# A change to a kernel

A Trainium2 kernel in raw Bass. Each change is traced through the code before it is run; then its result is given, and at the end why.

## The inputs

From the reference program:

~~~python
kernel_name = 'mk_conv_preact_d2_conv_nchw128_720ce3'
~~~

The reference program's inputs, by name, type and shape:

~~~text
x: float32 [4, 128, 128, 128]
L0_conv_ln0_g: float32 [128]
L0_conv_ln0_b: float32 [128]
L0_conv_ln1_g: float32 [128]
L0_conv_ln1_b: float32 [128]
L0_conv_ln2_g: float32 [128]
L0_conv_ln2_b: float32 [128]
L0_conv_W_out: float32 [128, 128]
L0_conv_W_whiten: float32 [128, 128]
L0_conv_W_key: float32 [512, 128]
L0_conv_W_recep: float32 [128, 128]
L0_conv_W_value: float32 [128, 512]
L1_conv_Wq: float32 [64, 128]
L1_conv_Wk: float32 [64, 128]
L1_conv_Wv: float32 [64, 128]
L1_conv_B: float32 [64, 64]
L1_conv_Wm: float32 [128, 64]
~~~

## The kernel

This version passes the check below. Parts that the changes do not touch are left out, as marked.

~~~python
from contextlib import ExitStack
import numpy as np
import concourse.bass as bass
from concourse import mybir
F32 = mybir.dt.float32
F32R = mybir.dt.float32r
ALU = mybir.AluOpType
ACT = mybir.ActivationFunctionType
C = 128
IMAGES = 4
PIXELS = 128 * 128
TILE = 512
TILES = PIXELS // TILE
ALL = IMAGES * TILES
PIECES = TILE // C
HID = 512
HJ = HID // C
IC = C // 2
PAIRS = TILES // 2
GROUP = C // 32
EPS = 1e-5
# ... lines 22 to 29 stand in the diff
assert HEAD + LOOPS * UNROLL == TILES and AHEAD * TILE == CHUNK
def piece(i):
    return slice(i * C, (i + 1) * C)
def preact_kernel(nc, x, consts, vecs, w_whiten, w_key_t, w_recep_t, w_value_t, w_out_t,
                  w_qkv_t, b_t, w_m_t, out):
    with ExitStack() as ctx:
        def sb(name, cols, dtype=F32):
            return ctx.enter_context(nc.sbuf_tensor(name, [C, cols], dtype))
        def sbs(names, cols):
            return [sb(n, cols) for n in names.split()]
        def sems(names):
            return [ctx.enter_context(nc.semaphore(n)) for n in names.split()]
        xs = sb("xs", 2 * PIXELS)
        cst = sb("cst", 2 * C)
        group_mean, ident = cst[:, piece(0)], cst[:, piece(1)]
        vec = sb("vec", 6)
        g0, b0, g1, b1, g2, b2 = (vec[:, i:i + 1] for i in range(6))
        vec_2 = sb("vec_2", 2)
        two_g0, two_b0 = vec_2[:, 0:1], vec_2[:, 1:2]
        whiten, recep_t, out_t, wm_t, exp_b = sbs("whiten recep_t out_t wm_t exp_b", C)
        key_t = sb("key_t", HID)
        value_t = sb("value_t", HJ * C)
        qkv_t = sb("qkv_t", 3 * IC)
        bt = sb("bt", IC)
        two_out_t = sb("two_out_t", C)
        raw_kr = sb("raw_kr", HID + C)
        wkr = sb("wkr", HID + C)
        wkr_hi, wkr_lo = sb("wkr_hi", HID + C, F32R), sb("wkr_lo", HID + C, F32R)
        bias_kr = sb("bias_kr", HJ + 1)
# ... lines 59 to 65 stand in the diff
        z_hi, z_lo = sb("z_hi", TILE, F32R), sb("z_lo", TILE, F32R)
        normed = sbs("normed0 normed1 normed2", TILE)
        kk = sb("kk", HJ * TILE)
        halves = sbs("halves0 halves1 halves2", PIECES * 6)
        total = sbs("total0 total1 total2", PIECES)
        apart, within, between = sbs("apart within between", PIECES)
        var = sbs("var0 var1 var2", PIECES)
        rstd = sbs("rstd0 rstd1 rstd2", PIECES)
        shift = sbs("shift0 shift1 shift2", PIECES)
        e, vs, qs, ev, rec, ratio, o = sbs("e vs qs ev rec ratio o", TILE)
        hx = sbs("hx0 hx1", TILE)
        ys = sbs("ys0 ys1", TILE)
        bank = [ctx.enter_context(nc.psum_tensor(f"bank{i}", [C, TILE], F32)) for i in range(8)]
        small = bank[7]
        first_loaded = sems(" ".join(f"first_loaded{i}" for i in range(CHUNKS)))
        weights_loaded, x_loaded, stored = sems("weights_loaded x_loaded stored")
        consts_set, setup_pe, setup_dve, exp_b_ready = sems("consts_set setup_pe setup_dve exp_b_ready")
        gn_pe, gn_dve, gn_gain, in_stats, x1_stats = sems("gn_pe gn_dve gn_gain in_stats x1_stats")
        gx_ready, t0_ready, t0_kept_ready, silu_ready, t1_ready, acc_ready, z_hi_ready, z_lo_ready = sems(
            "gx_ready t0_ready t0_kept_ready silu_ready t1_ready acc_ready z_hi_ready z_lo_ready")
# ... lines 86 to 88 left out
        between_ready = sems("between0_ready between1_ready between2_ready")
        var_ready = sems("var0_ready var1_ready var2_ready")
        rstd_ready = sems("rstd0_ready rstd1_ready rstd2_ready")
        shift_ready = sems("shift0_ready shift1_ready shift2_ready")
        normed_ready = sems("normed0_ready normed1_ready normed2_ready")
        back_done = sems("back0_done back1_done back2_done")
        w_done, k_done, r_done, v_done = sems("w_done k_done r_done v_done")
        relu_ready, k_ready, tanh_ready, ff_ready, x1_ready = sems("relu_ready k_ready tanh_ready ff_ready x1_ready")
        hx_ready, kb_done, vb_done, qb_done, den_done, num_done, ob_done = sems(
# ... lines 98 to 104 stand in the diff
            if isinstance(b, int):
# ... lines 106 to 113 stand in the diff
            def n(self, lag):
                return self.g - lag
            def place(self, lag):
                if isinstance(self.t, int) and self.t < lag:
                    return self.b + 1, self.t - lag + TILES
                return self.b, self.t - lag
            def wait(self, eng, sem_, count, each=1):
                if isinstance(count, int):
                    if count <= 0:
                        return
                    count = min(count, ALL)
# ... lines 125 to 144 stand in the diff
            with eng.Fori(1, IMAGES - 1) as b:
                image(b, True)
# ... lines 147 to 164 stand in the diff
        def _(sp):
            for dst, src in ((cst, consts), (vec, vecs)):
                sp.dma_start(dst[:, :], src).then_inc(weights_loaded, 16)
            for i in range(CHUNKS):
                at = slice(i * CHUNK, (i + 1) * CHUNK)
                sp.dma_start(xs[:, at], x[0, :, at]).then_inc(first_loaded[i], 16)
            for dst, src in ((whiten, w_whiten), (key_t, w_key_t), (recep_t, w_recep_t), (out_t, w_out_t),
                             (qkv_t, w_qkv_t), (bt, b_t), (wm_t, w_m_t)):
                sp.dma_start(dst[:, :], src).then_inc(weights_loaded, 16)
            sp.dma_start(value_t[:, :].rearrange("p (j c) -> p j c", j=HJ),
                         w_value_t.rearrange("(j p) c -> p j c", p=C)).then_inc(weights_loaded, 16)
            def columns(b, i):
                return xs[:, bass.ds((b % 2) * PIXELS + i * CHUNK, CHUNK)]
            def load(b, i):
                sp.dma_start(columns(b, i), x[b, :, bass.ts(i, CHUNK)]).then_inc(x_loaded, 16)
            def store(b, i):
                sp.wait_ge(y_ready, b * TILES + (i + 1) * (TILES // CHUNKS))
                sp.dma_start(out[b, :, bass.ts(i, CHUNK)], columns(b, i)).then_inc(stored, 16)
            load(1, 0)
            with sp.Fori(1, CHUNKS) as i:
                sp.wait_ge(x_loaded, i * 16)
                load(1, i)
            with sp.Fori(0, IMAGES - 2) as b:
                store(b, 0)
                with sp.Fori(1, CHUNKS) as i:
                    sp.wait_ge(stored, (b * CHUNKS + i) * 16)
                    sp.wait_ge(x_loaded, ((b + 1) * CHUNKS + i - 1) * 16)
                    load(b + 2, i - 1)
                    store(b, i)
                sp.wait_ge(stored, (b + 1) * CHUNKS * 16)
                sp.wait_ge(x_loaded, ((b + 2) * CHUNKS - 1) * 16)
                load(b + 2, CHUNKS - 1)
            with sp.Fori(IMAGES - 2, IMAGES) as b:
                with sp.Fori(0, CHUNKS) as i:
                    store(b, i)
            sp.wait_ge(stored, IMAGES * CHUNKS * 16)
        @block.tensor
        def _(pe):
            mm = nc.tensor.matmul
            def one(dst, lhs, rhs):
                return mm(dst, lhs, rhs, start=True, stop=True)
            def transpose_pieces(dst, src):
                for i in range(PIECES):
                    last = nc.tensor.transpose(dst[:, piece(i)], src[:, piece(i)], ident)
                return last
            pe.wait_ge(weights_loaded, 10 * 16)
            one(bank[0][:, :], whiten[:, :], key_t[:, :])
            one(bank[1][:, 0:C], whiten[:, :], recep_t[:, :]).then_inc(setup_pe, 1)
            pe.wait_ge(setup_dve, 4)
# ... lines 214 to 239 stand in the diff
                    return mm(dst, wkr_hi[:, w], z_lo[:, :], start=False, stop=True)
                def keys(j):
                    if st.on(4):
                        if j == 0:
                            need(z_lo_ready, n4 + 1)
                        count = n4 * HJ + j - 1
                        if not isinstance(count, int) or count > 0:
                            pe.wait_ge(relu_ready, count)
                        product(bank[3 + j % 2][:, :], piece(j)).then_inc(k_done, 1)
                def values(j, lag):
                    if st.on(lag):
                        if j == 0:
                            need(ff_ready, st.n(lag))
                        pe.wait_ge(k_ready, st.n(lag) * HJ + j + 1)
                        mm(bank[5][:, :], value_t[:, piece(j)], kk[:, j * TILE:(j + 1) * TILE],
# ... lines 255 to 298 stand in the diff
                st.wait(pe, normed_ready[0], st.n(0) + 1)
                st.wait(pe, normed_ready[1], st.n(1) + 1)
                st.wait(pe, normed_ready[2], st.n(3) + 1)
                st.wait(pe, relu_ready, st.n(4) + 1, HJ)
                st.wait(pe, tanh_ready, st.n(4) + 1)
                st.wait(pe, t1_ready, st.n(2) + 1)
                st.wait(pe, z_lo_ready, st.n(3) + 1)
                def need(sem_, count, each=1):
                    pair_wait(pe, sem_, b, count, each)
                def project(dst, which):
                    w = qkv_t[:, which * IC:(which + 1) * IC]
# ... lines 310 to 336 stand in the diff
            act.wait_ge(consts_set, 2)
            act.wait_ge(weights_loaded, 10 * 16)
            for h in range(2):
                q = slice(h * IC, (h + 1) * IC)
# ... lines 341 to 347 stand in the diff
                    st.wait(act, sem_, count, each)
                n0, n1, n2, n3, n4 = (st.n(i) for i in range(5))
                def relu(j):
                    if st.on(4):
                        count = (n4 - 1) * HJ + j + 1
                        if not isinstance(count, int) or count > 0:
                            act.wait_ge(v_done, count)
                        act.wait_ge(k_done, n4 * HJ + j + 1)
                        f(kk[:, j * TILE:(j + 1) * TILE], bank[3 + j % 2][:, :], ACT.Relu,
                          bias=bias_kr[:, j:j + 1]).then_inc(relu_ready, 1)
                def norm(i, lag):
                    if not st.on(lag):
                        return
                    n = st.n(lag)
                    need(shift_ready[i], n + 1)
                    need(back_done[i], n)
                    for q in range(PIECES):
                        last = f(normed[i][:, piece(q)], bank[i][:, piece(q)], ACT.Identity,
# ... lines 366 to 392 stand in the diff
                act.wait_ge(gn_dve, (norms_before(b, 1) + 1) * GN_DVE)
# ... lines 394 to 432 stand in the diff
                n3 = st.n(3)
                def square(j, lag):
                    if st.on(lag):
                        pool.wait_ge(relu_ready, st.n(lag) * HJ + j + 1)
                        k = kk[:, j * TILE:(j + 1) * TILE]
                        tt(k, k, k, ALU.mult).then_inc(k_ready, 1)
                def rsqrt(i, lag):
                    if st.on(lag):
                        need(var_ready[i], st.n(lag) + 1)
                        need(normed_ready[i], st.n(lag))
                        tt(rstd[i][:, :], var[i][:, :], minus_half[:, :], ALU.pow).then_inc(rstd_ready[i], 1)
                square(3, 5)
                if st.on(3):
                    need(t1_ready, n3 + 1)
# ... lines 447 to 474 stand in the diff
            dve.wait_ge(weights_loaded, 10 * 16)
            v.tensor_scalar(two_out_t[:, :], out_t[:, :], 2.0, None, ALU.mult).then_inc(setup_dve, 1)
            v.tensor_scalar(vec_2[:, :], vec[:, 0:2], 2.0, None, ALU.mult).then_inc(setup_dve, 1)
            dve.wait_ge(setup_pe, 1)
            v.tensor_copy(raw_kr[:, 0:HID], bank[0][:, :]).then_inc(setup_dve, 1)
            v.tensor_copy(raw_kr[:, HID:HID + C], bank[1][:, 0:C]).then_inc(setup_dve, 1)
            dve.wait_ge(setup_dve, 4)
            v.tensor_scalar(wkr[:, :], raw_kr[:, :], g2, None, ALU.mult).then_inc(setup_dve, 1)
            dve.wait_ge(setup_pe, 2)
            v.tensor_copy(bias_kr[:, :], bank[2][:, 0:HJ + 1]).then_inc(setup_dve, 1)
            v.tensor_scalar(half_bias_r[:, :], bank[2][:, HJ:HJ + 1], 0.5, None, ALU.mult).then_inc(setup_dve, 1)
            dve.wait_ge(setup_dve, 5)
            v.tensor_copy(wkr_hi[:, :], wkr[:, :]).then_inc(setup_dve, 1)
            dve.wait_ge(setup_dve, 8)
            v.tensor_tensor(wkr_lo[:, :], wkr[:, :], wkr_hi[:, :], ALU.subtract).then_inc(setup_dve, 1)
            dve.wait_ge(exp_b_ready, 1)
            v.memset(scratch[:, :], 0.0).then_inc(setup_dve, 1)
            for t in range(TILES):
# ... lines 493 to 525 stand in the diff
                    n = st.n(lag)
                    h = halves[i]
                    need(pix_done[i], n + 1)
                    for q in range(PIECES):
                        last = v.bn_stats(h[:, q * 6:(q + 1) * 6], bank[i][:, piece(q)])
                    last.then_inc(halves_ready[i], 1)
                    need(halves_ready[i], n + 1)
                    v.tensor_tensor(apart[:, :], h[:, 1::6], h[:, 4::6], ALU.subtract).then_inc(apart_ready[i], 1)
                    v.tensor_tensor(total[i][:, :], h[:, 1::6], h[:, 4::6], ALU.add)
                    v.scalar_tensor_tensor(out=within[:, :], in0=h[:, 2::6], scalar=C * epsilon, in1=h[:, 5::6],
                                           op0=ALU.add, op1=ALU.add)
                    need(apart_ready[i], n + 1)
                    v.scalar_tensor_tensor(out=between[:, :], in0=apart[:, :], scalar=0.25, in1=apart[:, :],
                                           op0=ALU.mult, op1=ALU.mult).then_inc(between_ready[i], 1)
                    need(between_ready[i], n + 1)
                    v.scalar_tensor_tensor(out=var[i][:, :], in0=within[:, :], scalar=1.0 / C, in1=between[:, :],
                                           op0=ALU.mult, op1=ALU.add).then_inc(var_ready[i], 1)
                def shifts(i, lag):
                    if st.on(lag):
                        need(rstd_ready[i], st.n(lag) + 1)
                        v.scalar_tensor_tensor(out=shift[i][:, :], in0=total[i][:, :], scalar=-0.5,
                                               in1=rstd[i][:, :], op0=ALU.mult, op1=ALU.mult)\
                         .then_inc(shift_ready[i], 1)
# ... lines 549 to 621 stand in the diff
    a = {k: np.asarray(v) for k, v in inputs.items()}
    l0, l1 = "L0_conv_", "L1_conv_"
    n = np.arange(C)
    consts = np.concatenate([
        (n[:, None] // GROUP == n[None, :] // GROUP) / GROUP,
        np.eye(C),
    ], axis=1).astype(np.float32)
    arrays = {
        "x": a["x"].reshape(IMAGES, C, PIXELS),
# ... lines 631 to 645 left out
    out = nc.dram_tensor("out", (IMAGES, C, PIXELS), F32, kind="ExternalOutput").ap()
    preact_kernel(nc, *args, out)
    r = run_bass_kernel_spmd(nc, [arrays], core_ids=[0])
    return r.results[0]["out"].reshape(IMAGES, C, 128, 128)
~~~

## The check

Each version is built for the chip and then run in the instruction-level simulator with its race detector on. The run must end, and the outputs must be finite and agree with the reference within bounds. A version can fail by a data race, a semaphore race, a deadlock, NaN or inf, wrong values, a read of memory that it has not written, or a refusal by the build. The simulator fills memory that was never written with NaN and refuses most reads of bytes that still belong to an earlier tile.

## Change 1, to the kernel above

~~~diff
--- before.py
+++ after.py
@@ -22,8 +22,9 @@
 CHUNKS = 8
 CHUNK = PIXELS // CHUNKS
 LAG = 6
-LAG_1 = 3
-HEAD = 8
+LAG_1 = 2
+FILL_1 = 4
+HEAD = LAG + 2
 UNROLL = 3
 LOOPS = (TILES - HEAD) // UNROLL
 AHEAD = TILES // LOOPS
@@ -59,7 +60,7 @@
         half_bias_r = sb("half_bias_r", 1)
         gn_in, gn_out = sbs("gn_in gn_out", TILES * 6)
         gn_mv = sb("gn_mv", 2)
-        gn_tmp = sb("gn_tmp", 4)
+        gn_tmp = sb("gn_tmp", 5)
         gain_in, shift_in, gain_out, shift_out, scratch = sbs("gain_in shift_in gain_out shift_out scratch", 1)
         minus_half = sb("minus_half", PIECES)
         gx, t0, t0_kept, s, t1, th, ff = sbs("gx t0 t0_kept s t1 th ff", TILE)
@@ -98,7 +99,7 @@
             "hx_ready kb_done vb_done qb_done den_done num_done ob_done")
         e_ready, vs_ready, qs_ready, ev_ready, rec_ready, ratio_ready, o_ready, ys_ready, y_ready = sems(
             "e_ready vs_ready qs_ready ev_ready rec_ready ratio_ready o_ready ys_ready y_ready")
-        GN_DVE, GN_PE = 6, 2
+        GN_DVE, GN_PE = 7, 2
         def norms_before(b, which):
             if which == 0:
                 return max(2 * b - 1, 0) if isinstance(b, int) else b * 2 - 1
@@ -106,8 +107,9 @@
                 return min(2 * b + 2, 2 * IMAGES - 1)
             return b * 2 + 2
         class Step:
-            def __init__(self, b, t, loop=None, u=None, ahead=False):
+            def __init__(self, b, t, loop=None, u=None, ahead=False, norm=None):
                 self.b, self.t, self.loop, self.u, self.ahead = b, t, loop, u, ahead
+                self.norm = norm or (None, None, None)
                 self.g = b * TILES + t
             def on(self, lag):
                 return not isinstance(self.g, int) or lag <= self.g < ALL + lag
@@ -125,20 +127,20 @@
                 eng.wait_ge(sem_, count * each)
         def tile_at(b, t):
             return xs[:, bass.ds((b % 2) * PIXELS + t * TILE, TILE)]
-        def run(eng, norm_in, norm_out, step, layer_1):
+        def run(eng, whole_norm, step, layer_1):
             def loop(b, ahead):
-                with eng.Fori(0, LOOPS) as i:
+                with eng.Fori(0, LOOPS - 1) as i:
                     for u in range(UNROLL):
                         step(Step(b, i * UNROLL + HEAD + u, i, u, ahead))
+                for u in range(UNROLL):
+                    norm = (b + 1, 0, u) if ahead and u > 0 else None
+                    step(Step(b, TILES - UNROLL + u, LOOPS - 1, u, ahead, norm))
             def image(b, ahead):
-                norm_in(b)
                 for t in range(HEAD):
-                    if t == LAG:
-                        norm_out(b - 1)
-                    step(Step(b, t))
+                    step(Step(b, t, norm=(b - 1, 1, t - LAG + 1) if t >= LAG else None))
                 layer_1(b - 1)
                 loop(b, ahead)
-            norm_in(0)
+            whole_norm(0, 0)
             for t in range(HEAD):
                 step(Step(0, t))
             loop(0, True)
@@ -147,18 +149,19 @@
             image(IMAGES - 1, False)
             for t in range(LAG):
                 step(Step(IMAGES, t))
-            norm_out(IMAGES - 1)
+            whole_norm(IMAGES - 1, 1)
             layer_1(IMAGES - 1)
         def pair_steps(eng):
-            yield from range(LAG_1)
-            with eng.Fori(LAG_1, PAIRS) as p:
-                yield p
+            yield from range(FILL_1)
+            with eng.Fori(0, (PAIRS - FILL_1) // 2) as i:
+                for u in range(2):
+                    yield i * 2 + FILL_1 + u
             yield from range(PAIRS, PAIRS + LAG_1)
         def pair_on(p, lag):
             return not isinstance(p, int) or lag <= p < PAIRS + lag
         def pair_wait(eng, sem_, b, count, each=1):
             if not isinstance(count, int) or count > 0:
-                eng.wait_ge(sem_, (b * PAIRS + count) * each)
+                eng.wait_ge(sem_, b * PAIRS * each + count)
         SETUP = 10
         block = ctx.enter_context(nc.Block())
         @block.sync
@@ -214,26 +217,28 @@
             for j in range(HJ + 1):
                 last = one(bank[2][:, j:j + 1], raw_kr[:, piece(j)], b2)
             last.then_inc(setup_pe, 1)
-            def group_norm(b, which):
+            def group_norm(b, which, part):
                 n = norms_before(b, which) * GN_DVE
-                pe.wait_ge(gn_dve, n + 1)
-                one(small[:, 0:1], group_mean, gn_mv[:, 0:1]).then_inc(gn_pe, 1)
-                pe.wait_ge(gn_dve, n + 4)
-                one(small[:, 1:2], group_mean, gn_tmp[:, 2:3]).then_inc(gn_pe, 1)
-                pe.wait_ge(gn_dve, n + 6)
-            def norm_in(b):
-                if not isinstance(b, int) or b:
-                    pe.wait_ge(z_lo_ready, b * TILES - 3)
-                group_norm(b, 0)
+                if part == 1:
+                    pe.wait_ge(gn_dve, n + 1)
+                    one(small[:, 0:1], group_mean, gn_mv[:, 0:1]).then_inc(gn_pe, 1)
+                if part == 2:
+                    pe.wait_ge(gn_dve, n + 5)
+                    one(small[:, 1:2], group_mean, gn_tmp[:, 2:3]).then_inc(gn_pe, 1)
+            def small_free(b, which, part):
+                pe.wait_ge(gn_dve, norms_before(b, which) * GN_DVE + (3 if part == 1 else 6))
+            def whole_norm(b, which):
+                if which == 1:
+                    pe.wait_ge(z_lo_ready, ALL)
+                for part in (1, 2):
+                    group_norm(b, which, part)
+                    small_free(b, which, part)
                 pe.wait_ge(setup_dve, SETUP)
-            def norm_out(b):
-                st = Step(IMAGES, LAG) if isinstance(b, int) and b == IMAGES - 1 else Step(b + 1, LAG)
-                st.wait(pe, z_lo_ready, st.n(3))
-                group_norm(b, 1)
             def step(st):
                 def need(sem_, count):
                     st.wait(pe, sem_, count)
-                n0, n1, n2, n3, n4, n5 = (st.n(i) for i in range(6))
+                n0, n1, n2, n3, n4 = (st.n(i) for i in range(5))
+                norm_part = st.norm[2]
                 def product(dst, w):
                     mm(dst, wkr_hi[:, w], z_hi[:, :], start=True, stop=False)
                     mm(dst, wkr_lo[:, w], z_hi[:, :], start=False, stop=False)
@@ -255,44 +260,54 @@
                            start=(j == 0), stop=(j == HJ - 1)).then_inc(v_done, 1)
                 if st.u == 0 and not (isinstance(st.b, int) and st.b == 0):
                     pe.wait_ge(ys_ready, st.b * TILES)
+                values(0, 5)
                 values(1, 5)
-                values(2, 5)
                 if st.on(3):
                     need(t1_ready, n3 + 1)
                     need(normed_ready[2], n3)
                     transpose_pieces(bank[2], t1).then_inc(pix_done[2], 1)
+                if norm_part == 2:
+                    need(z_lo_ready, n3)
+                    group_norm(*st.norm)
                 keys(0)
-                if st.on(1):
-                    need(normed_ready[0], n1 + 1)
-                    need(z_lo_ready, n3)
-                    transpose_pieces(bank[7], normed[0]).then_inc(back_done[0], 1)
-                values(3, 5)
-                keys(1)
-                keys(2)
-                if st.on(4):
-                    need(t1_ready, n2)
-                    product(bank[6][:, :], piece(HJ)).then_inc(r_done, 1)
                 if st.on(0):
                     need(gx_ready, n0 + 1)
                     need(normed_ready[0], n0)
                     transpose_pieces(bank[0], gx).then_inc(pix_done[0], 1)
+                values(2, 5)
+                if st.on(2):
+                    need(normed_ready[1], n2 + 1)
+                    need(t1_ready, n2)
+                    transpose_pieces(bank[6], normed[1]).then_inc(back_done[1], 1)
+                if st.on(1):
+                    need(normed_ready[0], n1 + 1)
+                    need(z_lo_ready, n3)
+                    if norm_part == 2:
+                        small_free(*st.norm)
+                    transpose_pieces(bank[7], normed[0]).then_inc(back_done[0], 1)
+                keys(1)
+                values(3, 5)
+                if st.on(4):
+                    need(silu_ready, n2 + 1)
+                    product(bank[6][:, :], piece(HJ)).then_inc(r_done, 1)
+                if norm_part == 1:
+                    need(t0_ready, n1 + 1)
+                    group_norm(*st.norm)
                 if st.on(1):
                     need(t0_ready, n1 + 1)
                     need(normed_ready[1], n1)
                     transpose_pieces(bank[1], t0).then_inc(pix_done[1], 1)
+                keys(2)
                 keys(3)
-                if st.on(2):
-                    need(normed_ready[1], n2 + 1)
-                    need(t1_ready, n2)
-                    need(tanh_ready, n4 + 1)
-                    transpose_pieces(bank[6], normed[1]).then_inc(back_done[1], 1)
-                values(0, 4)
                 if st.on(3):
                     need(normed_ready[2], n3 + 1)
                     need(t0_ready, n1 + 1)
+                    if norm_part == 1:
+                        small_free(*st.norm)
                     transpose_pieces(bank[7], normed[2]).then_inc(back_done[2], 1)
                 if st.on(2):
                     need(silu_ready, n2 + 1)
+                    need(tanh_ready, n4 + 1)
                     one(bank[6][:, :], two_out_t[:, :], s[:, :]).then_inc(w_done, 1)
             def layer_1(b):
                 st = Step(b + 1, HEAD - 1) if not isinstance(b, int) or b < IMAGES - 1 else Step(IMAGES, LAG - 1)
@@ -310,27 +325,29 @@
                     one(dst[0:IC, :], w, hx[0][:, :])
                     return one(dst[IC:C, :], w, hx[1][:, :])
                 for p in pair_steps(pe):
+                    if pair_on(p, 0):
+                        need(hx_ready, (p + 1) * 2, 2)
+                        need(e_ready, p)
+                        project(bank[0], 1).then_inc(kb_done, 1)
                     if pair_on(p, 1):
-                        need(hx_ready, p, 2)
-                        need(e_ready, p - 1)
-                        project(bank[0], 1).then_inc(kb_done, 1)
-                        need(vs_ready, p - 1)
+                        need(ev_ready, p)
+                        need(ratio_ready, p - 1)
+                        one(bank[3][:, :], exp_b[:, :], ev[:, :]).then_inc(num_done, 1)
+                    if pair_on(p, 0):
+                        need(vs_ready, p)
                         project(bank[1], 2).then_inc(vb_done, 1)
-                        need(qs_ready, p - 1)
+                        need(qs_ready, p)
                         project(bank[4], 0).then_inc(qb_done, 1)
-                    if pair_on(p, 2):
-                        need(e_ready, p - 1)
-                        need(rec_ready, p - 2)
+                        need(e_ready, p + 1)
+                        need(rec_ready, p)
                         one(bank[2][:, :], exp_b[:, :], e[:, :]).then_inc(den_done, 1)
-                        need(ev_ready, p - 1)
-                        need(ratio_ready, p - 2)
-                        one(bank[3][:, :], exp_b[:, :], ev[:, :]).then_inc(num_done, 1)
-                    if pair_on(p, 3):
-                        need(o_ready, p - 2)
-                        need(ys_ready, p - 3, 2)
-                        one(bank[6][:, :], wm_t[0:IC, :], o[0:IC, :])
-                        one(bank[7][:, :], wm_t[IC:C, :], o[IC:C, :]).then_inc(ob_done, 1)
-            run(pe, norm_in, norm_out, step, layer_1)
+                    if pair_on(p, 1):
+                        need(o_ready, p)
+                        for h in range(2):
+                            need(ys_ready, (p - 2) * 2 + h + 1, 2)
+                            half = slice(h * IC, (h + 1) * IC)
+                            one(bank[6 + h][:, :], wm_t[half, :], o[half, :]).then_inc(ob_done, 1)
+            run(pe, whole_norm, step, layer_1)
         @block.scalar
         def _(act):
             f = nc.scalar.activation
@@ -341,7 +358,7 @@
                 last = f(exp_b[q, q], bt[q, :], ACT.Exp)
             last.then_inc(exp_b_ready, 1)
             act.wait_ge(setup_dve, SETUP)
-            def no_norm(b):
+            def whole_norm(b, which):
                 pass
             def step(st):
                 def need(sem_, count, each=1):
@@ -366,27 +383,27 @@
                                  bias=shift[i][:, q:q + 1], scale=rstd[i][:, q:q + 1])
                     last.then_inc(normed_ready[i], 1)
                 relu(0)
+                if st.on(2):
+                    need(back_done[1], n2 + 1)
+                    need(w_done, n2)
+                    f(s[:, :], bank[6][:, :], ACT.Silu, bias=b1, scale=g1).then_inc(silu_ready, 1)
                 if st.on(1):
                     need(back_done[0], n1 + 1)
                     need(pix_done[1], n1)
                     need(t0_kept_ready, n1)
                     f(t0[:, :], bank[7][:, :], ACT.Identity, bias=two_b0, scale=two_g0).then_inc(t0_ready, 1)
                 relu(1)
-                relu(2)
+                norm(2, 3)
                 if st.on(4):
                     need(r_done, n4 + 1)
                     need(ff_ready, n4)
                     f(th[:, :], bank[6][:, :], ACT.Tanh, bias=half_bias_r[:, :], scale=0.5).then_inc(tanh_ready, 1)
-                norm(2, 3)
-                if st.on(2):
-                    need(back_done[1], n2 + 1)
-                    need(w_done, n2)
-                    f(s[:, :], bank[6][:, :], ACT.Silu, bias=b1, scale=g1).then_inc(silu_ready, 1)
-                relu(3)
+                relu(2)
                 if st.on(3):
                     need(back_done[2], n3 + 1)
                     need(k_done, n3, HJ)
                     f(z_hi[:, :], bank[7][:, :], ACT.Copy).then_inc(z_hi_ready, 1)
+                relu(3)
                 norm(0, 0)
                 norm(1, 1)
             def layer_1(b):
@@ -394,39 +411,41 @@
                 def need(sem_, count, each=1):
                     pair_wait(act, sem_, b, count, each)
                 for p in pair_steps(act):
-                    if pair_on(p, 1):
-                        need(kb_done, p)
-                        need(den_done, p - 1)
-                        need(ev_ready, p - 1)
-                        f(e[:, :], bank[0][:, :], ACT.Exp).then_inc(e_ready, 1)
-                        need(vb_done, p)
-                        f(vs[:, :], bank[1][:, :], ACT.Copy).then_inc(vs_ready, 1)
+                    def copy_y(h):
+                        need(ob_done, (p - 2) * 2 + h + 1, 2)
+                        need(y_ready, (p - 3) * 2 + h + 1, 2)
+                        f(ys[h][:, :], bank[6 + h][:, :], ACT.Copy).then_inc(ys_ready, 1)
                     if pair_on(p, 0):
                         need(qb_done, p)
                         for h in range(2):
                             f(hx[h][:, :], tile_at(b, p * 2 + h), ACT.Identity, bias=shift_out[:, :],
                               scale=gain_out[:, :]).then_inc(hx_ready, 1)
-                    if pair_on(p, 3):
-                        need(ob_done, p - 2)
-                        need(y_ready, p - 3, 2)
-                        for h in range(2):
-                            f(ys[h][:, :], bank[6 + h][:, :], ACT.Copy).then_inc(ys_ready, 1)
+                    if pair_on(p, 2):
+                        copy_y(0)
                     if pair_on(p, 1):
                         need(qb_done, p)
                         need(o_ready, p - 1)
                         f(qs[:, :], bank[4][:, :], ACT.Copy).then_inc(qs_ready, 1)
-            run(act, no_norm, no_norm, step, layer_1)
+                    if pair_on(p, 0):
+                        need(kb_done, p + 1)
+                        need(den_done, p)
+                        need(ev_ready, p)
+                        f(e[:, :], bank[0][:, :], ACT.Exp).then_inc(e_ready, 1)
+                        need(vb_done, p + 1)
+                        f(vs[:, :], bank[1][:, :], ACT.Copy).then_inc(vs_ready, 1)
+                    if pair_on(p, 2):
+                        copy_y(1)
+            run(act, whole_norm, step, layer_1)
         @block.gpsimd
         def _(pool):
             tt = nc.gpsimd.tensor_tensor
             nc.gpsimd.memset(minus_half[:, :], -0.5).then_inc(consts_set, 1)
             nc.gpsimd.memset(exp_b[:, :], 0.0).then_inc(consts_set, 1)
             pool.wait_ge(consts_set, 2)
-            def group_norm(b, which, gain):
-                pool.wait_ge(gn_dve, norms_before(b, which) * GN_DVE + 5)
+            def whole_norm(b, which):
+                pool.wait_ge(gn_dve, norms_before(b, which) * GN_DVE + 6)
+                gain = (gain_in, gain_out)[which]
                 tt(gain[:, :], gn_tmp[:, 3:4], minus_half[:, 0:1], ALU.pow).then_inc(gn_gain, 1)
-            def norm_in(b):
-                group_norm(b, 0, gain_in)
             def step(st):
                 def need(sem_, count):
                     st.wait(pool, sem_, count)
@@ -447,28 +466,31 @@
                     acc = tile_at(*st.place(3))
                     tt(acc, acc, t1[:, :], ALU.add).then_inc(acc_ready, 1)
                 rsqrt(2, 3)
+                if st.norm[2] == 2:
+                    whole_norm(*st.norm[:2])
                 square(0, 4)
+                rsqrt(0, 0)
                 square(1, 4)
+                rsqrt(1, 1)
                 square(2, 4)
-                rsqrt(0, 0)
-                rsqrt(1, 1)
-            def norm_out(b):
-                group_norm(b, 1, gain_out)
             def layer_1(b):
                 def need(sem_, count, each=1):
                     pair_wait(pool, sem_, b, count, each)
                 for p in pair_steps(pool):
-                    if pair_on(p, 1):
-                        need(vs_ready, p)
-                        need(e_ready, p)
-                        need(num_done, p - 1)
+                    def add_y(h):
+                        need(ys_ready, (p - 2) * 2 + h + 1, 2)
+                        y = tile_at(b, (p - 2) * 2 + h)
+                        tt(y, y, ys[h][:, :], ALU.add).then_inc(y_ready, 1)
+                    if pair_on(p, 2):
+                        add_y(0)
+                    if pair_on(p, 0):
+                        need(vs_ready, p + 1)
+                        need(e_ready, p + 1)
+                        need(num_done, p)
                         tt(ev[:, :], e[:, :], vs[:, :], ALU.mult).then_inc(ev_ready, 1)
-                    if pair_on(p, 3):
-                        for h in range(2):
-                            pool.wait_ge(ys_ready, b * TILES + (p - 3) * 2 + h + 1)
-                            y = tile_at(b, (p - 3) * 2 + h)
-                            tt(y, y, ys[h][:, :], ALU.add).then_inc(y_ready, 1)
-            run(pool, norm_in, norm_out, step, layer_1)
+                    if pair_on(p, 2):
+                        add_y(1)
+            run(pool, whole_norm, step, layer_1)
         @block.vector
         def _(dve):
             v = nc.vector
@@ -493,33 +515,46 @@
                 if t % (TILES // CHUNKS) == 0:
                     dve.wait_ge(first_loaded[t // (TILES // CHUNKS)], 16)
                 v.bn_stats(gn_in[:, t * 6:(t + 1) * 6], xs[:, t * TILE:(t + 1) * TILE]).then_inc(in_stats, 1)
-            def group_norm(b, which, stats, gain, shift_):
+            def group_norm(b, which, part):
                 n = norms_before(b, which)
+                stats, gain, shift_ = (gn_in, gain_in, shift_in) if which == 0 else (gn_out, gain_out, shift_out)
                 def done(k):
                     dve.wait_ge(gn_dve, n * GN_DVE + k)
                 mean, channel_var = gn_mv[:, 0:1], gn_mv[:, 1:2]
-                off, off2, about, group_var = (gn_tmp[:, i:i + 1] for i in range(4))
+                off, off2, about, group_var, group = (gn_tmp[:, i:i + 1] for i in range(5))
+                if part == 0:
+                    v.bn_aggr(gn_mv[:, :], stats[:, :]).then_inc(gn_dve, 1)
+                elif part == 1:
+                    dve.wait_ge(gn_pe, n * GN_PE + 1)
+                    v.tensor_copy(group, small[:, 0:1]).then_inc(gn_dve, 1)
+                    v.tensor_tensor(off, mean, small[:, 0:1], ALU.subtract).then_inc(gn_dve, 1)
+                    done(3)
+                    v.tensor_tensor(off2, off, off, ALU.mult).then_inc(gn_dve, 1)
+                    done(4)
+                    v.tensor_tensor(about, channel_var, off2, ALU.add).then_inc(gn_dve, 1)
+                elif part == 2:
+                    dve.wait_ge(gn_pe, n * GN_PE + 2)
+                    v.tensor_scalar(group_var, small[:, 1:2], EPS, None, ALU.add).then_inc(gn_dve, 1)
+                else:
+                    dve.wait_ge(gn_gain, n + 1)
+                    v.scalar_tensor_tensor(out=shift_[:, :], in0=group, scalar=-1.0, in1=gain[:, :],
+                                           op0=ALU.mult, op1=ALU.mult).then_inc(gn_dve, 1)
+                    done(7)
+            def stats_taken(b, which):
+                if which == 0:
+                    dve.wait_ge(in_stats, (b + 1) * TILES)
+                else:
+                    dve.wait_ge(x1_stats, (b + 1) * TILES)
+            def whole_norm(b, which):
+                stats_taken(b, which)
                 v.memset(scratch[:, :], 0.0)
-                v.bn_aggr(gn_mv[:, :], stats[:, :]).then_inc(gn_dve, 1)
-                dve.wait_ge(gn_pe, n * GN_PE + 1)
-                v.tensor_tensor(off, mean, small[:, 0:1], ALU.subtract).then_inc(gn_dve, 1)
-                done(2)
-                v.tensor_tensor(off2, off, off, ALU.mult).then_inc(gn_dve, 1)
-                done(3)
-                v.tensor_tensor(about, channel_var, off2, ALU.add).then_inc(gn_dve, 1)
-                dve.wait_ge(gn_pe, n * GN_PE + 2)
-                v.tensor_scalar(group_var, small[:, 1:2], EPS, None, ALU.add).then_inc(gn_dve, 1)
-                dve.wait_ge(gn_gain, n + 1)
-                v.scalar_tensor_tensor(out=shift_[:, :], in0=small[:, 0:1], scalar=-1.0, in1=gain[:, :],
-                                       op0=ALU.mult, op1=ALU.mult).then_inc(gn_dve, 1)
-                done(6)
-            def norm_in(b):
-                dve.wait_ge(in_stats, (b + 1) * TILES)
-                group_norm(b, 0, gn_in, gain_in, shift_in)
+                for part in range(4):
+                    group_norm(b, which, part)
             def step(st):
                 def need(sem_, count, each=1):
                     st.wait(dve, sem_, count, each)
                 n0, n1, n2, n3, n4, n5, n6 = (st.n(i) for i in range(7))
+                norm_b, norm_which, norm_part = st.norm
                 def moments(i, lag, epsilon):
                     if not st.on(lag):
                         return
@@ -549,73 +584,87 @@
                 def next_stats(k):
                     t = st.loop * AHEAD + k
                     v.bn_stats(gn_in[:, bass.ds(t * 6, 6)], tile_at(st.b + 1, t)).then_inc(in_stats, 1)
+                early = norm_part == 1 and norm_which == 0
+                if st.on(6):
+                    need(x1_ready, n6 + 1)
+                if st.ahead and early:
+                    dve.wait_ge(x_loaded, (st.b * CHUNKS + st.loop + 1) * 16)
                 if st.on(0):
                     need(pix_done[0], n0)
                     v.tensor_scalar(gx[:, :], tile_at(*st.place(0)), gain_in[:, :], shift_in[:, :],
                                     ALU.mult, ALU.add).then_inc(gx_ready, 1)
+                elif st.on(6):
+                    v.memset(scratch[:, :], 0.0)
+                if st.on(6):
+                    slot = st.place(6)[1]
+                    v.bn_stats(gn_out[:, bass.ds(slot * 6, 6)], tile_at(*st.place(6))).then_inc(x1_stats, 1)
+                if early:
+                    next_stats(2)
+                    next_stats(3)
                 if st.on(2):
                     need(t0_ready, n2 + 1)
                     need(t1_ready, n2)
+                    if norm_part == 1:
+                        stats_taken(norm_b, norm_which)
                     v.tensor_copy(t0_kept[:, :], t0[:, :]).then_inc(t0_kept_ready, 1)
+                if norm_part == 1:
+                    group_norm(norm_b, norm_which, 0)
+                if norm_part == 2:
+                    group_norm(norm_b, norm_which, 2)
                 moments(2, 3, 4 * EPS)
-                if st.on(6):
-                    need(ff_ready, n6 + 1)
-                    need(acc_ready, n6 + 1)
-                    x1 = tile_at(*st.place(6))
-                    v.tensor_tensor(x1, x1, ff[:, :], ALU.add).then_inc(x1_ready, 1)
+                moments(0, 0, EPS)
                 if st.ahead:
                     dve.wait_ge(x_loaded, (st.b * CHUNKS + st.loop + 1) * 16)
+                shifts(2, 3)
+                if st.ahead and not norm_part:
+                    next_stats(0 if st.u == 0 else st.u + 1)
+                    if st.u == 0:
+                        next_stats(1)
                 if st.on(5):
                     need(v_done, n5 + 1, HJ)
                     need(tanh_ready, n5 + 1)
                     need(x1_ready, n5)
                     v.scalar_tensor_tensor(out=ff[:, :], in0=th[:, :], scalar=1.0, in1=bank[5][:, :],
                                            op0=ALU.add, op1=ALU.mult).then_inc(ff_ready, 1)
-                if st.ahead:
-                    next_stats(0 if st.u == 0 else st.u + 1)
-                if st.on(6):
-                    need(x1_ready, n6 + 1)
+                if norm_part == 1:
+                    group_norm(norm_b, norm_which, 1)
+                shifts(0, 0)
+                moments(1, 1, 4 * EPS)
+                if st.on(5):
+                    need(ff_ready, n5 + 1)
+                    need(acc_ready, n5 + 1)
+                    x1 = tile_at(*st.place(5))
+                    v.tensor_tensor(x1, x1, ff[:, :], ALU.add).then_inc(x1_ready, 1)
                 if st.on(3):
-                    shifts(2, 3)
-                elif st.on(6):
-                    v.memset(scratch[:, :], 0.0)
-                if st.on(6):
-                    slot = st.place(6)[1]
-                    v.bn_stats(gn_out[:, bass.ds(slot * 6, 6)], tile_at(*st.place(6))).then_inc(x1_stats, 1)
-                moments(0, 0, EPS)
-                moments(1, 1, 4 * EPS)
-                shifts(0, 0)
+                    need(z_hi_ready, n3 + 1)
+                    v.tensor_tensor(z_lo[:, :], bank[7][:, :], z_hi[:, :], ALU.subtract).then_inc(z_lo_ready, 1)
                 if st.on(2):
                     need(w_done, n2 + 1)
                     need(t0_kept_ready, n2 + 1)
                     need(pix_done[2], n2)
                     need(acc_ready, n2)
                     v.tensor_tensor(t1[:, :], bank[6][:, :], t0_kept[:, :], ALU.add).then_inc(t1_ready, 1)
-                if st.on(3):
-                    need(z_hi_ready, n3 + 1)
-                    v.tensor_tensor(z_lo[:, :], bank[7][:, :], z_hi[:, :], ALU.subtract).then_inc(z_lo_ready, 1)
                 shifts(1, 1)
-                if st.ahead and st.u == 0:
-                    next_stats(1)
-            def norm_out(b):
-                dve.wait_ge(x1_stats, (b + 1) * TILES)
-                group_norm(b, 1, gn_out, gain_out, shift_out)
+                if norm_part == 2:
+                    group_norm(norm_b, norm_which, 3)
             def layer_1(b):
                 def need(sem_, count, each=1):
                     pair_wait(dve, sem_, b, count, each)
                 for p in pair_steps(dve):
-                    if pair_on(p, 2):
-                        need(den_done, p - 1)
-                        need(ratio_ready, p - 2)
+                    if pair_on(p, 1):
+                        need(num_done, p)
+                        need(rec_ready, p)
+                        need(o_ready, p - 1)
+                        v.tensor_tensor(ratio[:, :], rec[:, :], bank[3][:, :], ALU.mult).then_inc(ratio_ready, 1)
+                        need(qs_ready, p)
+                        need(ratio_ready, p)
+                        need(ob_done, (p - 1) * 2, 2)
+                        v.tensor_tensor(o[:, :], qs[:, :], ratio[:, :], ALU.mult).then_inc(o_ready, 1)
+                    if pair_on(p, 0):
+                        need(den_done, p + 1)
+                        need(ratio_ready, p)
                         v.reciprocal(rec[:, :], bank[2][:, :]).then_inc(rec_ready, 1)
-                        need(num_done, p - 1)
-                        need(rec_ready, p - 1)
-                        v.tensor_tensor(ratio[:, :], rec[:, :], bank[3][:, :], ALU.mult).then_inc(ratio_ready, 1)
-                        need(qs_ready, p - 1)
-                        need(ratio_ready, p - 1)
-                        need(ob_done, p - 2)
-                        v.tensor_tensor(o[:, :], qs[:, :], ratio[:, :], ALU.mult).then_inc(o_ready, 1)
-            run(dve, norm_in, norm_out, step, layer_1)
+            run(dve, whole_norm, step, layer_1)
 def kernel(**inputs):
     import concourse.bacc as bacc
     from concourse.bass_utils import run_bass_kernel_spmd
~~~

### Trace

1. Hunks in order.
- Constants: `LAG_1` 2, `FILL_1` 4, `HEAD = LAG + 2`, still 8.
- `gn_tmp` grows to 5 columns; `GN_DVE` becomes 7.
- `Step` gains `norm`. `run` peels the last trip and spreads the group norm over steps. `pair_steps` unrolls by two; `pair_wait` adds `count` unscaled.
- PE: `group_norm` in parts, `small_free`, a new step order (banks 0 to 7), a new `layer_1` (banks 0-4, 6, 7).
- ACT: silu, norm 2, tanh and the relus are reordered; `layer_1` is reordered.
- Pool: `whole_norm` waits on count 6; rsqrt order; `add_y` per half.
- DVE: parts 0 to 3, `stats_taken`, x1 at lag 5, `gn_out` statistics moved early, `next_stats` regrouped, `layer_1` lag 1.

2. Loop cover. `HEAD + LOOPS * UNROLL == TILES` gives 8 + 8*3 = 32 and AHEAD = 4. The dynamic loop covers t = 8..28 and the peeled trip t = 29, 30, 31 with loop 7. The norm of (b+1, 0) has part 1 at t=30 and part 2 at t=31. `image` gives (b-1, 1) part 1 at t=6 and part 2 at t=7.

3. Norm numbering. Execution order is in0, in1, out0, in2, out1, in3, out2, out3. `norms_before` gives 0, 1, 2, 3, 4, 5, 6, 7 for these. Increments per norm: one aggregate, four in part 1, one in part 2, one in part 3, so 7. PE's second matmul waits n+5, which is `about`; Pool waits n+6, which is `group_var`. The counts agree.

4. Does `small` (bank 7) collide? Part 1 on PE follows `need(t0_ready, n1 + 1)`, so ACT's read of bank 7 is over, and the next bank 7 write waits `small_free` at n+3, after both `group` and `off` have read column 0. Part 2 follows `need(z_lo_ready, n3)`, and the next write waits n+6. Both overwrites are held, and `group` in `gn_tmp` column 4 saves the mean for part 3.

5. Can part 1 deadlock at t=30? DVE's part 1 sits after ff, which needs `values(3, 5)` and the previous tanh. PE's part 1 sits after the r product, which needs silu. ACT's silu needs only back 1 and the previous w. ACT's later norm 2 needs shift 2, issued on DVE before ff. No cycle appears.

6. Bank 6. The cycle is back 1, silu, r product, tanh, w, t1, then the next back 1 on `t1_ready` n2. The product's wait is now silu n2+1. In the drain at g=130 no silu is new, but `need(t1_ready, n3 + 1)` asks 128 earlier in that step. At g=131 `keys(0)` waits relu_ready 507, which ACT issues after tanh of tile 126, and ACT is strict FIFO. Bank 6 holds.

7. Bank 5 and `kk`. All four `values` are now lag 5, and `values(0, 5)` waits `ff_ready` n5, the previous reader. `relu(j)` waits `v_done` (n4-1)*4+j+1, issued by PE in the same step ahead of the matching key block. Closed.

8. Statistics of the next image. Trip 7: u=0 does k=0 and 1; u=1 is `early`, does 2 and 3 after its `x_loaded` wait; u=2 has `norm_part` 2 and does none. In total 32 per image, and `stats_taken` asks (b+2)*32 before the aggregate of image b+1. Every `gn_in` slot is covered by that wait.

9. `gain_in` at t=31: gx of tile 31 is issued on DVE before part 2, and Pool writes the gain only after part 2's increment, which follows gx on that FIFO queue. `shift_in` is written last in the step. The next image's gx comes after `done(7)`.

10. Statistics of the output norm, t=6 of image 1 on DVE (g=38). The lines in order are `slot = st.place(6)[1]`, `v.bn_stats(gn_out[:, bass.ds(slot * 6, 6)], ...)`, then `stats_taken(norm_b, norm_which)`, `v.tensor_copy(t0_kept...)`, and `group_norm(norm_b, norm_which, 0)`, which runs `v.bn_aggr(gn_mv[:, :], stats[:, :])` over all of `gn_out`. Does the aggregate see only image 0?

11. With t=6, `place(6)` has t not below lag, so it returns (1, 0): slot 0. At t=5 it returned slot 31 of image 0, so image 0 was already complete. The step at t=6 therefore writes image 1's tile 0 into `gn_out` columns 0-5 before image 0 is aggregated. The old code called `norm_out(b - 1)` before `step` at `t == LAG`, so slot 0 was still image 0's.

12. Is that write ordered against the aggregate? The wait is `x1_stats >= (norm_b + 1) * TILES` = 32. Image 0's tiles bring the semaphore to 32; the slot 0 write makes it 33. The wait can pass on tile 31's increment, before the new write has landed. The intervening `t0_ready` and `t1_ready` waits count work from earlier steps and do not depend on this `bn_stats`. So a write and a read of `gn_out[:, 0:6]` on DVE have no semaphore between them. The Trainium skill's Vector engine page states that the pipeline drain does not make a same-engine read after write safe; it measured one intervening op as enough on the chip, and `t0_kept` intervenes there, but a detector that goes by semaphores has no edge. The code itself waits elsewhere on same-engine results, such as `need(ff_ready, n5 + 1)` and `done(3)`.

13. Even where the order happens to hold, the value is wrong: image 0's group statistics take 31 of their 32 tiles from image 0 and one from image 1. The same happens for images 1 and 2 at t=6 of images 2 and 3. Image 3's `whole_norm` follows step `t = 5` of the drain and is clean. The shift in mean and variance is of the order of one part in a thousand for similarly distributed images, so it may stay within the bounds.

14. `layer_1`, pair p. `pair_steps` gives 0..3, then 4..15, then 16 and 17. ob of pair p-1 waits ys count (p-2)*2+h+1, the last read of that bank half; `copy_y` waits the matching ob and the earlier y. num waits `ev_ready` p, written by Pool one step before. DVE's o waits `ob_done` (p-1)*2, both halves of the previous o reader. `pair_wait` scales only the base, and the callers now pass scaled counts. No fault there.

15. Weighing. The one fault is at t=6: `bn_stats` into slot 0 of `gn_out` ahead of `bn_aggr`, with a wait one count too low to cover it. The detector would meet the unordered write and read during the run, before outputs are compared; if it accepts DVE order, slightly wrong statistics follow, possibly within bounds. The forecast is a data race on `gn_out`, with wrong values behind it.

Verdict before the run: it fails with a data race (chance of passing: 30 in 100).

### Result

The version failed with a data race.

~~~text
RaceCondition: Single-core race (core 0)
READ(gn_out) without proper synchronization with prior op WRITE(gn_out) which is DVE instruction #1434, but this READ is only synchronized with DVE instructions through #1431.
Prior Instruction I-10517 : DVE BNStats out=[dt.float32@gn_out_set:[[192, 128], [1, 6]]] in=[dt.float32@xs_set:R[DVE_tmp_10009][[32768, 128], [1, 512]]]  update:S[x1_stats]++1
Current Instruction I-10522 : DVE BNStatsAggregate out=[dt.float32@gn_mv_set:[[2, 128], [1, 2]]] in=[dt.float32@gn_out_set:[[192, 128], [1, 192]]]  update:S[gn_dve]++1
~~~

## Trying a fix

Step 11 of the trace names this fault: the `BNStats` is #1434, writing `gn_out` slot 0, and the `BNStatsAggregate` is covered only through #1431. Image b-1 must be aggregated first, and slot 0 must then be written behind that read's `gn_dve` increment.

~~~diff
--- before.py
+++ after.py
@@ -596,7 +596,4 @@
                 elif st.on(6):
                     v.memset(scratch[:, :], 0.0)
-                if st.on(6):
-                    slot = st.place(6)[1]
-                    v.bn_stats(gn_out[:, bass.ds(slot * 6, 6)], tile_at(*st.place(6))).then_inc(x1_stats, 1)
                 if early:
                     next_stats(2)
@@ -610,4 +607,8 @@
                 if norm_part == 1:
                     group_norm(norm_b, norm_which, 0)
+                    dve.wait_ge(gn_dve, norms_before(norm_b, norm_which) * GN_DVE + 1)
+                if st.on(6):
+                    slot = st.place(6)[1]
+                    v.bn_stats(gn_out[:, bass.ds(slot * 6, 6)], tile_at(*st.place(6))).then_inc(x1_stats, 1)
                 if norm_part == 2:
                     group_norm(norm_b, norm_which, 2)
~~~

At t=6 the aggregate now follows exactly the 32 increments it waits for, and the new `gn_dve` wait orders the slot 0 write after its read. Only DVE waits on `x1_stats`, so the later statistics add no cycle between engines, and every count stays. The first race may have hidden another in the reordered steps or in `layer_1`, which is the main remaining risk. Chance of passing: 77 in 100.

The patched version passed the check.

The pass, which was not on a chip, confirms that the patched order satisfies the check; the move was not run without the new wait. It is a cure. "exactly the 32 increments" is true for image 1 only: images 2 and 3 wait for 64 and 96. At t=30 the new wait adds unneeded order, since slot 24 of `gn_out` is not being aggregated.

## Why change 1 failed

A reduction over a buffer must be ordered after every write whose data it takes, and before the write that reuses a slot for the next data. That the drain does not make a same-engine read after write safe comes from the Trainium skill's Vector engine page; that a semaphore is asked for even with an operation in between comes from the check.

Before the change, `norm_out(b - 1)` ran ahead of `step` at `t == LAG`, and its `done(6)` held the next slot 0 write back. A chip would be harmed by the changed order: if the write lands first, one tile in 32 belongs to the wrong image. At image 1, a wait for 33 would order that write before the read and still leave the wrong tile in the statistics.

The trace in hindsight. The forecast of the change was right. Steps 10 to 12 decided it, and they hold. The size in step 13, "one part in a thousand", is an estimate that was not run. The result settles step 12's doubt: the intervening `t0_kept` copy gives the detector no ordering. Step 9's order for `gain_in` stays in the patched version, which passed. Whether the contaminated statistics would have exceeded the bounds stays open.

To carry over. When a whole-buffer reduction, or a write to one of its slots, is moved in a pipelined step, check that each slot written before the reduction still belongs to the data being reduced, that the wait ahead of the reduction covers that write, and that the write which reuses a slot is ordered after the reduction.
